# A change to a kernel

A Trainium2 kernel in Tile. Each change is traced through the code before it is run; then its result is given, and at the end why.

## The inputs

From the reference program:

~~~python
kernel_name = 'mk_perceiver_d1_seqx_r2_420c5b'
~~~

The reference program's inputs, by name, type and shape:

~~~text
x: float32 [8, 64, 512]
ctx_1024: float32 [8, 1601, 512]
L0_xattn_Wq: float32 [512, 512]
L0_xattn_Wk: float32 [512, 512]
L0_xattn_Wv: float32 [512, 512]
L0_xattn_gru_wih: float32 [1536, 512]
L0_xattn_gru_whh: float32 [1536, 512]
L0_xattn_gru_bih: float32 [1536]
L0_xattn_gru_bhh: float32 [1536]
L0_xattn_slot_norm_w: float32 [512]
L0_xattn_input_norm_w: float32 [512]
L0_attn_Wqkv: float32 [1536, 512]
L0_attn_bqkv: float32 [1536]
L0_attn_Wo: float32 [512, 512]
L0_attn_bo: float32 [512]
L0_ffn_router_w: float32 [512, 8]
L0_ffn_router_b: float32 [8]
L0_ffn_routed_w1: float32 [8, 512, 256]
L0_ffn_routed_w3: float32 [8, 512, 256]
L0_ffn_routed_w2: float32 [8, 256, 512]
L0_ffn_shared_w1: float32 [2, 512, 256]
L0_ffn_shared_w3: float32 [2, 512, 256]
L0_ffn_shared_w2: float32 [2, 256, 512]
~~~

## The kernel

This version passes the check below.

~~~python
from contextlib import ExitStack
import concourse.bass as bass
import concourse.tile as tile
from concourse import mybir
from concourse.bass import ts
from concourse.masks import make_identity
from concourse._compat import with_exitstack
F32 = mybir.dt.float32
I32 = mybir.dt.int32
AF = mybir.ActivationFunctionType
ALU = mybir.AluOpType
AX = mybir.AxisListType
P = 128
D = 512
DC = D // P
B, S = 8, 64
NPAIR = B * S // P
M = 1601
MT = 12
TAIL = M - MT * P
NMT = MT + 1
ITERS = 3
HEADS, HD = 16, 32
E, E_SH, HF = 8, 2, 256
TOP = 2
DX = D + 2
NB_MOST = 12
NB = (TOP * B * S + E * (P - 1)) // P
RSQRT_SEED = 0x5F3759DF
GW = 4 * P
GROUPS = tuple((lo, min(lo + GW, M)) for lo in range(0, M, GW))
NG = M // GW
@with_exitstack
def perceiver_kernel(
    ctx: ExitStack,
    tc: tile.TileContext,
    x, ctxp, wq, wk, wv, wihT, whhT, bih, bhh, snw, inw,
    wqkvT, bqkv, woT, bo,
    rw, rb, w1, w3, w2, sw1, sw3, sw2,
    out,
):
    nc = tc.nc
    const = ctx.enter_context(tc.tile_pool(name="const", bufs=1))
    big = ctx.enter_context(tc.tile_pool(name="big", bufs=1))
    small = ctx.enter_context(tc.tile_pool(name="small", bufs=3))
    ps = ctx.enter_context(tc.tile_pool(name="ps", bufs=4, space=bass.MemoryType.PSUM))
    dram = ctx.enter_context(
        tc.tile_pool(name="dram", bufs=1, space=bass.MemoryType.DRAM)
    )
    phase = ctx.enter_context(ExitStack())
    def phase_pool(name):
        phase.close()
        return phase.enter_context(tc.tile_pool(name=name, bufs=1, reuse_waits="tile"))
    SLOTS = {"w": (7, NPAIR * DX), "nat": (5, 4 * D), "ctxT": (5, 4 * D)}
    def chunk(name, tag="w"):
        bufs, width = SLOTS[tag]
        return big.tile([P, width], F32, tag=tag, name=name, bufs=bufs)
    def chunk3(name, tag="w", a=DC):
        return chunk(name, tag)[:, :2048].rearrange("p (a f) -> p a f", a=a)
    def bank(name, tag="ring"):
        return ps.tile([P, 512], F32, tag=tag, name=name)
    copies = [0]
    def evacuate(dst, src):
        copies[0] += 1
        if copies[0] % 2:
            nc.vector.tensor_copy(dst, src)
        else:
            nc.scalar.copy(dst, src)
    def rsqrt(dst, v, n, name):
        nc.vector.tensor_scalar(
            dst.bitcast(I32), v.bitcast(I32), 1, None, ALU.logical_shift_right
        )
        nc.vector.tensor_scalar(
            dst.bitcast(I32), dst.bitcast(I32), -1.0, float(RSQRT_SEED), ALU.mult, ALU.add
        )
        t = small.tile([P, 2 * NMT], F32, tag="newton", name=f"newton_{name}")[:, :n]
        for _ in range(3):
            nc.vector.tensor_mul(t, dst, dst)
            nc.vector.scalar_tensor_tensor(t, t, -0.5, v, ALU.mult, ALU.mult)
            nc.vector.scalar_tensor_tensor(dst, t, 1.5, dst, ALU.add, ALU.mult)
    ident = const.tile([P, P], F32, name="ident")
    make_identity(nc, ident)
    def transpose4(src, name, rows=P, tag="ring"):
        pt = bank(f"tr_{name}", tag).rearrange("p (c m) -> p c m", c=DC)
        for c in range(DC):
            nc.tensor.transpose(pt[:, c, :rows], src[:rows, ts(c, P)], ident[:rows, :rows])
        return pt[:, :, :rows]
    xall = const.tile([P, NPAIR, D], F32, name="xall")
    def queue(dst, src):
        return tc.keep_in_program_order(nc.sync.dma_start(dst, src))
    def load_w(src, j, name, eng=None, dst=None):
        t = chunk3(name) if dst is None else dst
        issue = eng if eng is queue else eng.dma_start
        issue(t, src[:, ts(j, 512)].rearrange("(c p) f -> p c f", p=P))
        return t
    wq_s, wk_s = chunk3("wq", "nat"), chunk3("wk", "nat")
    for c in range(DC):
        nc.scalar.dma_start(wq_s[:, c, :], wq[ts(c, P), :])
        queue(wk_s[:, c, :], wk[ts(c, P), :])
    snw_s = const.tile([P, DC], F32, name="snw_s")
    inw_s = const.tile([P, DC], F32, name="inw_s")
    with nc.allow_non_contiguous_dma(reason="two short vectors onto partitions"):
        nc.gpsimd.dma_start(snw_s, snw.rearrange("(c p) -> p c", p=P))
        nc.gpsimd.dma_start(inw_s, inw.rearrange("(c p) -> p c", p=P))
    queue(xall, x.rearrange("(t p) d -> p t d", p=P))
    qscale = const.tile([P, DC], F32, name="qscale")
    nc.vector.tensor_scalar_mul(qscale, inw_s, float(D) ** -0.5)
    rw_s = const.tile([P, DC, E], F32, name="rw_s")
    nc.gpsimd.dma_start(rw_s, rw.rearrange("(c p) e -> p c e", p=P))
    wih_s = [chunk3("wih_0"), chunk3("wih_1")]
    wvv = load_w(wv, 0, "wv", queue)
    load_w(wihT, 0, "wih_0", queue, wih_s[0])
    rb_b = const.tile([P, E], F32, name="rb_b")
    nc.gpsimd.dma_start(rb_b, rb.partition_broadcast(P))
    ones = const.tile([P, 1], F32, name="ones")
    nc.gpsimd.memset(ones, 1.0)
    def matmul4(dst, lhsT, rhs, start=True, stop=True):
        for c in range(DC):
            nc.tensor.matmul(
                dst, lhsT=lhsT(c), rhs=rhs(c),
                start=start and c == 0, stop=stop and c == DC - 1,
            )
    pw = [bank(f"pwqk_{dc}") for dc in range(DC)]
    for c in range(DC):
        for dc in range(DC):
            nc.tensor.matmul(
                pw[dc], lhsT=wq_s[:, c, ts(dc, P)], rhs=wk_s[:, c, :],
                start=c == 0, stop=c == DC - 1,
            )
    def layernorm(src, name, n=1):
        mv = small.tile([P, NPAIR, 2], F32, tag="mv", name=f"mv_{name}")
        for i in range(n):
            st = small.tile([P, 6], F32, tag="bnst", name=f"bnst_{name}_{i}")
            nc.vector.bn_stats(st, src[:, i, :])
            nc.vector.bn_aggr(mv[:, i, :], st)
        v = small.tile([P, NPAIR], F32, tag="lnv", name=f"lnv_{name}")[:, :n]
        r = small.tile([P, NPAIR], F32, tag="lnr", name=f"lnr_{name}")[:, :n]
        nc.vector.tensor_scalar_add(v, mv[:, :n, 1], 1e-5)
        rsqrt(r, v, n, f"ln_{name}")
        return mv, r
    def normalised(dst, src, mv, r, i):
        nc.vector.tensor_scalar(
            dst, src, mv[:, i, 0:1], r[:, i : i + 1], ALU.subtract, ALU.mult
        )
    mv0, r0 = layernorm(xall, "in", NPAIR)
    kept = [
        [
            dram.tile([P, DC * (hi - lo)], F32, name=f"kept_{b}_{g}")
            for g, (lo, hi) in enumerate(GROUPS)
        ]
        for b in range(B)
    ]
    rms_of, inv_of = {}, {}
    lead = [(t, it) for t in (0, 2) for it in range(ITERS)]
    trail = [(t, it) for t in (1, 3) for it in range(ITERS)]
    stages = [("X", lead[0]), ("X", trail[0]), ("Y", lead[0])]
    for n in range(1, len(lead)):
        stages += [("X", lead[n]), ("Y", trail[n - 1]), ("X", trail[n]), ("Y", lead[n])]
    stages.append(("Y", trail[-1]))
    HW = 2 * D
    tiles = {}
    places = {"nat": [], "ctxT": []}
    held = {"tail": 0, "tailT": 0}
    plan = {tag: [] for tag in (*places, *held)}
    BUFS = {"tail": 2, "tailT": 2}
    def widen(tag, n):
        for i in range(n):
            c = chunk(f"ring_{tag}_{len(tiles)}_{i}", tag)
            places[tag] += [c[:, :HW], c[:, HW : 2 * HW]]
    for pos, (half, (t, it)) in enumerate(stages):
        if half == "Y" or it == 0:
            for k in range(MT // 2):
                for j in range(2):
                    plan["nat"].append((pos, ("row", half, t, it, j, k)))
            for j in range(2):
                plan["tail"].append((pos, ("row", half, t, it, j, MT // 2)))
        if half == "X":
            kind = "col" if it else "made"
            for g in range(NG):
                for ch in range(2):
                    for j in range(2):
                        plan["ctxT"].append((pos, (kind, half, t, it, j, g, ch)))
            for j in range(2):
                plan["tailT"].append((pos, (kind, half, t, it, j, NG)))
    def by_chunk(ct):
        return ct.rearrange("p (c m) -> p c m", m=GW)
    def tail_columns(name):
        return big.tile(
            [P, DC * TAIL], F32, tag="tailT", name=f"pT_{name}", bufs=BUFS["tailT"]
        )
    def load(tag, key):
        kind, half, t, it, j, k = key[:6]
        b, name = 2 * t + j, f"{2 * t + j}_{k}_{half}{it}"
        if tag == "ctxT":
            ct = places[tag].pop(0)
            queue(ct, kept[b][k][:, ts(key[6], HW)])
            tiles[key] = ct
        elif tag == "tailT":
            held[tag] += 1
            ct = tail_columns(name)
            queue(ct, kept[b][k])
            tiles[key] = ct
        elif tag == "nat":
            c = places[tag].pop(0)
            src = ctxp[b, : MT * P, :].rearrange("(p i) d -> p i d", i=MT)
            queue(c.rearrange("p (a f) -> p a f", a=2), src[:, 2 * k : 2 * k + 2, :])
            tiles[key] = c
        else:
            held[tag] += 1
            tl = big.tile([P, D], F32, tag="tail", name=f"tail_{name}", bufs=BUFS["tail"])
            queue(tl[:TAIL], ctxp[b, MT * P :, :])
            tiles[key] = tl
    def pump():
        while True:
            ready = [
                (q[0][0], tag) for tag, q in plan.items()
                if q and q[0][1][0] != "made"
                and (places[tag] if tag in places else held[tag] < BUFS[tag])
            ]
            if not ready:
                return
            tag = min(ready)[1]
            load(tag, plan[tag].pop(0)[1])
    def made(tag, t, j, *which):
        key = ("made", "X", t, 0, j, *which)
        n = next(i for i, (_, k) in enumerate(plan[tag]) if k == key)
        assert all(k[0] == "made" for _, k in plan[tag][:n])
        plan[tag].pop(n)
        if tag in places:
            ct = places[tag].pop(0)
        else:
            held[tag] += 1
            ct = tail_columns(f"{2 * t + j}_a")
        tiles[key] = ct
        return ct
    def done(tag, *tiles):
        if tag in places:
            places[tag] += tiles
        else:
            held[tag] -= len(tiles)
        pump()
    def row_tile(half, t, it, j, i):
        c = tiles[("row", half, t, it, j, i // 2)]
        return c[:, ts(i % 2, D)] if i < MT else c[:TAIL]
    def row_used(half, t, it, j, i):
        c = tiles[("row", half, t, it, j, i // 2)]
        if i == MT:
            done("tail", c)
        elif i % 2:
            done("nat", c)
    def prepare(t):
        ss = small.tile([P, NMT, 2], F32, tag="pss", name=f"pss_{t}", bufs=4)
        nc.gpsimd.memset(ss, 0.0)
        for g, (lo, hi) in enumerate(GROUPS):
            for j in range(2):
                b = 2 * t + j
                if g < NG:
                    ct = [made("ctxT", t, j, g, ch) for ch in range(2)]
                    parts = [by_chunk(c) for c in ct]
                else:
                    ct = [made("tailT", t, j, g)]
                    c3 = ct[0].rearrange("p (c m) -> p c m", c=DC)
                    parts = [c3[:, ts(ch, 2), :] for ch in range(2)]
                for i in range(lo // P, (hi + P - 1) // P):
                    src = row_tile("X", t, 0, j, i)
                    k = src.shape[0]
                    pt = transpose4(src, f"p_{b}_{i}", k, "gate")
                    cols = slice(i * P - lo, i * P - lo + k)
                    nc.vector.tensor_copy(parts[0][:, :, cols], pt[:, :2, :])
                    nc.scalar.copy(parts[1][:, :, cols], pt[:, 2:, :])
                    nc.scalar.activation(
                        src, src, AF.Square, accum_out=ss[:k, i, j : j + 1]
                    )
                    row_used("X", t, 0, j, i)
                for ch, c in enumerate(ct):
                    dst = kept[b][g][:, ts(ch, HW)] if g < NG else kept[b][g]
                    nc.gpsimd.dma_start(dst, c)
            yield g
        v = small.tile([P, NMT, 2], F32, tag="pv", name=f"pv_{t}", bufs=2)
        nc.vector.tensor_scalar(v, ss, 1.0 / D, 1e-6, ALU.mult, ALU.add)
        ri = const.tile([P, NMT, 2], F32, name=f"inv_{t}")
        flat = "p i j -> p (i j)"
        rsqrt(ri.rearrange(flat), v.rearrange(flat), 2 * NMT, f"p_{t}")
        rms = const.tile([P, NMT, 2], F32, name=f"rms_{t}")
        nc.vector.tensor_mul(rms, v, ri)
        inv_of[t], rms_of[t] = ri, rms
    bq_t = const.tile([P, 3 * HEADS], F32, name="bq_t")
    b_i = const.tile([P, 3 * D], F32, name="b_i")
    b_hn = const.tile([P, D], F32, name="b_hn")
    nc.gpsimd.dma_start(b_i, bih.partition_broadcast(P))
    nc.gpsimd.dma_start(b_hn, bhh[2 * D :].partition_broadcast(P))
    work = phase_pool("slot_work")
    widen("nat", SLOTS["nat"][0] - 2)
    widen("ctxT", SLOTS["ctxT"][0])
    pump()
    load_w(wihT, 1, "wih_1", queue, wih_s[1])
    wih_2 = []
    for c, tag in enumerate(("r", "z", "sT", "quT")):
        w = work.tile([P, D], F32, tag=tag, name=f"wih_2_{c}", bufs=1 if c < 2 else 2)
        queue(w, wihT[ts(c, P), 2 * D :])
        wih_2.append(w)
    wqk = chunk3("wqk")
    for dc in range(DC):
        if dc % 2:
            nc.vector.tensor_scalar_mul(wqk[:, dc, :], pw[dc], snw_s[:, dc : dc + 1])
        else:
            nc.scalar.mul(wqk[:, dc, :], pw[dc], snw_s[:, dc : dc + 1])
    b_h = work.tile([P, NMT * P], F32, tag="wide", name="b_h", bufs=3)[:, : 2 * D]
    nc.gpsimd.dma_start(b_h, bhh[: 2 * D].partition_broadcast(P))
    nc.vector.tensor_add(b_i[:, : 2 * D], b_i[:, : 2 * D], b_h)
    slots_of, sT_of = {}, {}
    def attend(t, it, first=lambda g: None, behind_q=lambda: None):
        n = f"{t}_{it}"
        slots = slots_of[t]
        sT = work.tile([P, DC, P], F32, tag="sT", name=f"sT_{n}", bufs=2)
        nc.vector.tensor_copy(sT, transpose4(slots, f"s_{n}"))
        sT_of[t] = sT
        ss = small.tile([P, 1], F32, tag="sss", name=f"sss_{n}")
        q = work.tile([P, D], F32, tag="nat", name=f"q_{n}", bufs=2)
        nc.scalar.activation(q, slots, AF.Square, accum_out=ss)
        nc.vector.tensor_scalar(ss, ss, 1.0 / D, 1e-6, ALU.mult, ALU.add)
        ri = small.tile([P, 1], F32, tag="sri", name=f"sri_{n}")
        pq = bank(f"pq_{n}")
        matmul4(pq, lambda c: sT[:, c, :], lambda c: wqk[:, c, :])
        behind_q()
        nc.scalar.copy(q, pq)
        rsqrt(ri, ss, 1, f"s_{n}")
        qT = work.tile([P, DC, P], F32, tag="quT", name=f"qT_{n}", bufs=2)
        nc.vector.tensor_mul(
            qT, transpose4(q, f"q_{n}"), qscale.unsqueeze(2).to_broadcast([P, DC, P])
        )
        raw = work.tile([P, NMT * P], F32, tag="wide", name=f"raw_{n}", bufs=3)
        for g, (lo, hi) in enumerate(GROUPS):
            first(g)
            sc = bank(f"sc_{n}_{g}")[:, : hi - lo]
            kind = "col" if it else "made"
            for c in range(DC):
                ct = [
                    tiles[(kind, "X", t, it, j, g, *((c // 2,) if g < NG else ()))]
                    for j in range(2)
                ]
                for j in range(2):
                    cols = (
                        by_chunk(ct[j])[:, c % 2, :] if g < NG
                        else ct[j].rearrange("p (c m) -> p c m", c=DC)[:, c, :]
                    )
                    nc.tensor.matmul(
                        sc[j * S : (j + 1) * S, :], lhsT=qT[:, c, ts(j, S)], rhs=cols,
                        start=c == 0, stop=c == DC - 1,
                    )
                if g < NG and c % 2:
                    done("ctxT", *ct)
                elif g == NG and c == DC - 1:
                    done("tailT", *ct)
            nc.scalar.mul(raw[:, lo:hi], sc, ri)
        e = work.tile([P, NMT * P], F32, tag="wide", name=f"e_{n}", bufs=3)
        mx = small.tile([P, 2 * NMT], F32, tag="mx", name=f"mx_{n}")
        sm = small.tile([P, 2 * NMT], F32, tag="sm", name=f"sm_{n}")
        inv = inv_of[t].rearrange("p i j -> p (i j)")
        rms = rms_of[t].rearrange("p i j -> p (i j)")
        part = work.tile([P, P], F32, tag="part", name=f"part_{n}", bufs=2)
        def softmax(lo):
            hi = min(lo + 4, NMT)
            k = P if lo < MT else TAIL
            pt = bank(f"tr_e_{n}_{lo}")[:k, : (hi - lo) * P]
            for i in range(lo, hi):
                nc.tensor.transpose(pt[:, ts(i - lo, P)], raw[:, i * P : i * P + k], ident)
            yield
            r, w = slice(2 * lo, 2 * hi), 2 * (hi - lo)
            def rows3(v):
                return v.rearrange("p (r k) -> p r k", k=S)
            def wide(v):
                return v[:k, r].unsqueeze(2).to_broadcast([k, w, S])
            ee = rows3(e[:k, lo * P : hi * P])
            mxr, smr = mx[:k, r], sm[:k, r]
            nc.vector.reduce_max(mxr, rows3(pt), axis=AX.X)
            nc.vector.tensor_sub(ee, rows3(pt), wide(mx))
            nc.vector.tensor_mul(ee, ee, wide(inv))
            nc.scalar.activation(ee, ee, AF.Exp)
            nc.vector.reduce_sum(smr, ee, axis=AX.X)
            nc.vector.reciprocal(smr, smr)
            nc.vector.tensor_mul(smr, smr, inv[:k, r])
            nc.vector.tensor_mul(ee, ee, wide(sm))
            prod = raw[:k, lo * P : hi * P]
            nc.gpsimd.tensor_mul(rows3(prod), ee, wide(rms))
            if hi - lo > 1:
                nc.gpsimd.tensor_add(prod[:, : 2 * P], prod[:, : 2 * P], prod[:, 2 * P :])
                one = part if lo == 0 else prod[:, :P]
                nc.gpsimd.tensor_add(one, prod[:, :P], prod[:, P : 2 * P])
            if lo:
                nc.gpsimd.tensor_add(part[:k], part[:k], prod[:, :P])
        for lo in (0, 4):
            for _ in softmax(lo):
                pass
        late = [softmax(lo) for lo in range(8, NMT, 4)]
        return (e.rearrange("p (i k) -> p i k", k=P), part), late
    def recur(t, it, js=(0, 1, 2), banks=None):
        n = f"{t}_{it}"
        if banks is None:
            banks = [bank(f"{g}_{n}", "gate") for g in ("pr", "pz", "phn", "pxn")]
        for j in js:
            matmul4(
                banks[j], lambda c: sT_of[t][:, c, :], lambda c: whh_s[j][:, c, :],
                stop=j == 2,
            )
        return banks
    def update(t, it, att, banks=None, late=()):
        n = f"{t}_{it}"
        e, part = att
        slots = slots_of[t]
        H = D // 2
        pu, rs = bank(f"pu_{n}"), bank(f"rs_{n}")
        for i in range(NMT):
            k = P if i < MT else TAIL
            for j in range(2):
                nc.tensor.matmul(
                    pu[j * S : (j + 1) * S, :],
                    lhsT=e[:k, i, ts(j, S)], rhs=row_tile("Y", t, it, j, i),
                    start=i == 0, stop=i == MT,
                )
                row_used("Y", t, it, j, i)
        tc.keep_in_program_order(
            nc.tensor.matmul(rs[:, :1], lhsT=part, rhs=ones, start=True, stop=True)
        )
        pr, pz, phn, pxn = banks or recur(t, it)
        cs = small.tile([P, 1], F32, tag="cs", name=f"cs_{n}")
        nc.vector.tensor_scalar_add(cs, rs[:, :1], 1e-6)
        nc.vector.reciprocal(cs, cs)
        upd = work.tile([P, D], F32, tag="nat", name=f"upd_{n}", bufs=2)
        nc.vector.tensor_scalar_mul(upd[:, :H], pu[:, :H], cs)
        nc.scalar.mul(upd[:, H:], pu[:, H:], cs)
        for part_of_it in late:
            next(part_of_it)
        uT = work.tile([P, DC, P], F32, tag="quT", name=f"uT_{n}", bufs=2)
        tr_u = transpose4(upd, f"u_{n}")
        half = DC // 2
        nc.vector.tensor_copy(uT[:, :half], tr_u[:, :half])
        nc.scalar.copy(uT[:, half:], tr_u[:, half:])
        for part_of_it in late:
            for _ in part_of_it:
                pass
        for j, pg in enumerate((pr, pz, pxn)):
            matmul4(
                pg, lambda c: uT[:, c, :], lambda c: wvi[j][:, c, :], start=j == 2
            )
        r = work.tile([P, D], F32, tag="r", name=f"r_{n}")
        z = work.tile([P, D], F32, tag="z", name=f"z_{n}")
        new = work.tile([P, D], F32, tag="slots", name=f"slots_{t}_{it + 1}", bufs=4)
        nc.vector.tensor_add(new, phn, b_hn)
        nc.vector.tensor_add(r, pr, b_i[:, :D])
        nc.scalar.activation(r, r, AF.Tanh, scale=0.5)
        nc.vector.tensor_add(z, pz, b_i[:, D : 2 * D])
        nc.scalar.activation(z, z, AF.Tanh, scale=0.5)
        nc.vector.scalar_tensor_tensor(new, r, 1.0, new, ALU.add, ALU.mult)
        nc.vector.scalar_tensor_tensor(r, new, 0.5, pxn, ALU.mult, ALU.add)
        nc.vector.tensor_add(r, r, b_i[:, 2 * D :])
        nc.scalar.activation(r, r, AF.Tanh)
        nc.vector.tensor_sub(new, slots, r)
        nc.vector.scalar_tensor_tensor(new, z, 1.0, new, ALU.add, ALU.mult)
        nc.vector.scalar_tensor_tensor(new, new, 0.5, r, ALU.mult, ALU.add)
        slots_of[t] = new
        if it == ITERS - 1:
            add = nc.vector if (t, it) == trail[-1] else nc.gpsimd
            add.tensor_add(xall[:, t, :], xall[:, t, :], new)
    wvi = [chunk3(f"wvi_{j}") for j in range(3)]
    whh_s, wvi_done = [], []
    def fold_values(j):
        for dc in range(DC):
            pw = bank(f"pwvi_{j}_{dc}")
            matmul4(
                pw, lambda c: wvv[:, c, ts(dc, P)],
                lambda c: wih_s[j][:, c, :] if j < 2 else wih_2[c],
            )
            nc.scalar.mul(wvi[j][:, dc, :], pw, inw_s[:, dc : dc + 1])
    def start_group(g):
        if g % 2:
            return
        for n in (g, g + 1):
            next(columns)
            if g == 0 and not wvi_done:
                fold_values(n)
        if g == 0 and not wvi_done:
            whh_s.extend(load_w(whhT, j, f"whh_{j}", queue) for j in range(2))
        if g:
            for _ in columns:
                pass
    att, begun, late = {}, {}, ()
    for pos, (half, (t, it)) in enumerate(stages[:-1]):
        if pos == 1:
            fold_values(2)
            wvi_done.append(True)
            whh_s.append(load_w(whhT, 2, "whh_2", queue))
        if half == "Y":
            update(t, it, att.pop(t), begun.pop((t, it), None), late)
            late = ()
            continue
        if it == 0:
            slots_of[t] = work.tile([P, D], F32, tag="slots", name=f"slots_{t}_0", bufs=4)
            normalised(slots_of[t], xall[:, t, :], mv0, r0, t)
            columns = prepare(t)
            if pos == 0:
                widen("nat", 2)
                pump()
            att[t], late = attend(t, it, start_group)
            if stages[pos + 1][0] == "X":
                for part_of_it in late:
                    for _ in part_of_it:
                        pass
                late = ()
            continue
        other = stages[pos + 1][1]
        begun[other] = recur(*other, (0, 2))
        att[t], late = attend(t, it, behind_q=lambda: recur(*other, (1,), begun[other]))
    NI = 8
    A = 4
    scale = float(HD) ** -0.5
    bq_n = work.tile([P, P], F32, tag="part", name="bq_n", bufs=2)[: 3 * HEADS]
    bq_n = bq_n.rearrange("n (q c) -> n q c", q=4)
    for q in range(4):
        queue(bq_n[:, q, :], bqkv.rearrange("(n c) -> n c", c=HD))
    wqkv_s = [
        load_w(wqkvT, j, f"wqkv_{j}", queue, chunk3(f"wqkv_{j}", "ctxT")) for j in range(3)
    ]
    wo_s = load_w(woT, 0, "wo", queue, chunk3("wo", "ctxT"))
    pb = bank("tr_bq")
    nc.tensor.transpose(
        pb[:, : 3 * HEADS], bq_n.rearrange("n q c -> n (q c)"), ident[: 3 * HEADS, : 3 * HEADS]
    )
    nc.vector.tensor_copy(bq_t, pb[:, : 3 * HEADS])
    heads_of, vn_of, psc_of, po_of = {}, {}, {}, {}
    def attn_qkv(t, mv, r, i, tag):
        hx = work.tile([P, D], F32, tag="nat", name=f"ha_{t}", bufs=2)
        normalised(hx, xall[:, t, :], mv, r, i)
        hT = work.tile([P, DC, P], F32, tag="quT", name=f"haT_{t}", bufs=2)
        nc.scalar.copy(hT, transpose4(hx, f"ha_{t}"))
        heads = chunk(f"heads_{t}", tag)
        tr = []
        for j in range(3):
            pp = bank(f"pqkv_{t}_{j}")
            matmul4(pp, lambda c: hT[:, c, :], lambda c: wqkv_s[j][:, c, :])
            blk = work.tile([P, D], F32, tag="slots", name=f"qkvT_{t}_{j}", bufs=4)
            nc.vector.transpose(blk, pp)
            re = heads[:, ts(j, D)].rearrange("p (i g a) -> p i g a", i=NI, a=A)
            bias = bq_t[:, ts(j, HEADS)].unsqueeze(2).unsqueeze(3)
            nc.gpsimd.tensor_add(
                re.rearrange("p i g a -> p g i a"),
                blk.rearrange("p (g i a) -> p g i a", g=HEADS, a=A),
                bias.to_broadcast([P, HEADS, NI, A]),
            )
            tr.append(re.rearrange("p i g a -> p i (g a)"))
        pv = bank(f"pv_{t}").rearrange("p (i c) -> p i c", i=4)
        for ip in range(4):
            nc.tensor.transpose(
                pv[:, ip, :], tr[2][:, 2 * ip : 2 * ip + 2, :].rearrange("p i s -> p (i s)"),
                ident,
            )
        if t % 2 == 0:
            wide = work.tile([P, NMT * P], F32, tag="wide", name=f"vn_{t}", bufs=3)
            vn_of[t], vn_of[t + 1] = (
                wide[:, ts(h, D)].rearrange("p (i c) -> p i c", i=4) for h in range(2)
            )
        nc.scalar.copy(vn_of[t], pv)
        heads_of[t] = tr
    def attn_scores(tp):
        psc = [
            bank(f"psc_{tp}_{q}", "gate").rearrange("p (i t) -> p i t", t=64) for q in range(4)
        ]
        for h in range(2):
            qT, kT, _ = heads_of[2 * tp + h]
            for i in range(NI):
                for q in range(4):
                    r = slice(q * 32, (q + 1) * 32)
                    nc.tensor.matmul(
                        psc[q][h * 64 : h * 64 + 64, i, :],
                        lhsT=qT[r, i, :], rhs=kT[r, i, :], start=True, stop=True,
                    )
        psc_of[tp] = psc
    def attn_softmax(tp):
        psc = psc_of[tp]
        po = po_of[tp] = [
            bank(f"po_{tp}_{par}").rearrange("p (h s) -> p h s", h=2) for par in range(2)
        ]
        for q in range(4):
            mx = small.tile([P, NI], F32, tag="amx", name=f"amx_{tp}_{q}", bufs=2)
            nc.vector.reduce_max(mx, psc[q], axis=AX.X)
            e = work.tile([P, NI, 64], F32, tag="sT", name=f"ae_{tp}_{q}", bufs=2)
            nc.vector.tensor_sub(e, psc[q], mx.unsqueeze(2).to_broadcast([P, NI, 64]))
            nc.scalar.activation(e, e, AF.Exp, scale=scale)
            sm = small.tile([P, NI], F32, tag="asm", name=f"asm_{tp}_{q}", bufs=2)
            nc.vector.reduce_sum(sm, e, axis=AX.X)
            nc.vector.reciprocal(sm, sm)
            nc.vector.tensor_mul(e, e, sm.unsqueeze(2).to_broadcast([P, NI, 64]))
            pt = bank(f"pat_{tp}_{q}").rearrange("p (i s) -> p i s", i=4)
            for ip in range(4):
                nc.tensor.transpose(
                    pt[:, ip, :],
                    e[:, 2 * ip : 2 * ip + 2, :].rearrange("p i s -> p (i s)"),
                    ident,
                )
            eT = work.tile([P, 4, P], F32, tag="nat", name=f"aeT_{tp}_{q}", bufs=2)
            nc.scalar.copy(eT, pt)
            for ip in range(4):
                for h in range(2):
                    for par in range(2):
                        r = slice(par * 64, par * 64 + 64)
                        nc.tensor.matmul(
                            po[par][q * 32 : q * 32 + 32, h, ts(ip, 64)],
                            lhsT=vn_of[2 * tp + h][r, ip, ts(q, 32)],
                            rhs=eT[r, ip, ts(h, 64)],
                            start=True, stop=True,
                        )
    def attn_out(tp):
        po = po_of[tp]
        for h in range(2):
            t = 2 * tp + h
            oT = work.tile([P, HEADS, 4, 2, A], F32, tag="slots", name=f"oT_{t}", bufs=4)
            for par in range(2):
                copy = (nc.vector.tensor_copy, nc.scalar.copy)[par]
                copy(
                    oT[:, :, :, par, :].rearrange("p g i a -> p i g a"),
                    po[par][:, h, :].rearrange("p (i g a) -> p i g a", i=4, a=A),
                )
            on = work.tile([P, D], F32, tag="nat", name=f"on_{t}", bufs=2)
            nc.vector.transpose(on, oT.rearrange("p g i r a -> p (g i r a)"))
            onT = work.tile([P, DC, P], F32, tag="quT", name=f"onT_{t}", bufs=2)
            nc.scalar.copy(onT, transpose4(on, f"on_{t}"))
            pp = bank(f"pwo_{t}")
            matmul4(pp, lambda c: onT[:, c, :], lambda c: wo_s[:, c, :])
            nc.vector.tensor_add(xall[:, t, :], pp, xall[:, t, :])
    NT = NPAIR * P
    HC = HF // P
    lg = const.tile([P, NPAIR, E], F32, name="lg")
    def load_expert(n, tags, wa, wb, wc, behind=lambda inst: inst):
        up = chunk3(f"up_{n}", tags[0])
        behind(queue(up[:, :, :HF], wa.rearrange("(c p) f -> p c f", p=P)))
        queue(up[:, :, HF:], wb.rearrange("(c p) f -> p c f", p=P))
        dn = chunk(f"dn_{n}", tags[1])[:, : HC * D].rearrange("p (c f) -> p c f", c=HC)
        queue(dn, wc.rearrange("(c p) f -> p c f", p=P))
        return up, dn
    def ffn_norm(tp):
        mv, r = layernorm(xall[:, 2 * tp : 2 * tp + 2, :], f"ffn_{tp}", 2)
        for h in range(2):
            t = 2 * tp + h
            normalised(rows_h[:, t, :D], xall[:, t, :], mv, r, h)
            nc.scalar.copy(hT[:, :, ts(t, P)], transpose4(rows_h[:, t, :D], f"hf_{t}"))
            nc.gpsimd.tensor_copy(rows_of[1][:, t, :D], rows_h[:, t, :D])
        for h in range(2):
            t = 2 * tp + h
            pl = bank(f"pl_{t}")
            matmul4(pl[:, :E], lambda c: hT[:, c, ts(t, P)], lambda c: rw_s[:, c, :])
            nc.vector.tensor_add(lg[:, t, :], pl[:, :E], rb_b)
    def gated(dst, th, pa, pb):
        nc.scalar.activation(th, pa, AF.Tanh, scale=0.5)
        nc.vector.scalar_tensor_tensor(th, th, 1.0, pa, ALU.add, ALU.mult)
        nc.vector.scalar_tensor_tensor(dst, th, 0.5, pb, ALU.mult, ALU.mult)
    def shared_up(e, tp, tags):
        up = shared[e][0]
        n = f"s{e}_{tp}"
        cols = ts(tp, 2 * P)
        g = chunk(f"g_{n}", tags[1])[:, :D] if tags[1] in SLOTS else work.tile(
            [P, D], F32, tag=tags[1], name=f"g_{n}", bufs=3
        )
        g = g.rearrange("p (c m) -> p c m", c=HC)
        for hc in range(HC):
            pab = bank(f"pab_{n}_{hc}")
            pa, pb = pab[:, : 2 * P], pab[:, 2 * P :]
            matmul4(pa, lambda c: up[:, c, ts(hc, P)], lambda c: hT[:, c, cols])
            matmul4(pb, lambda c: up[:, c, ts(HC + hc, P)], lambda c: hT[:, c, cols])
            th = work.tile([P, D], F32, tag=tags[0], name=f"th_{n}_{hc}")[:, : 2 * P]
            gated(g[:, hc, :], th, pa, pb)
        return g
    def shared_down(e, tp, g, at=lambda add: add()):
        dn = shared[e][1]
        for h in range(2):
            t = 2 * tp + h
            py = bank(f"py_s{e}_{tp}_{h}")
            for hc in range(HC):
                nc.tensor.matmul(
                    py, lhsT=g[:, hc, ts(h, P)], rhs=dn[:, hc, :],
                    start=hc == 0, stop=hc == HC - 1,
                )
            at(lambda t=t, py=py: tc.keep_in_program_order(
                nc.vector.tensor_add(xall[:, t, :], py, xall[:, t, :])
            ))
    mv, r = layernorm(xall[:, :2, :], "att_01", 2)
    attn_qkv(0, mv, r, 0, "w")
    attn_qkv(1, mv, r, 1, "ctxT")
    update(*trail[-1], att.pop(trail[-1][0]))
    attn_scores(0)
    mv, r = layernorm(xall[:, 2:3, :], "att_2")
    attn_qkv(2, mv, r, 0, "nat")
    bo_b = big.tile([P, D], F32, tag="tail", name="bo_b", bufs=BUFS["tail"])
    queue(bo_b, bo.partition_broadcast(P))
    for t in range(3):
        nc.gpsimd.tensor_add(xall[:, t, :], xall[:, t, :], bo_b)
    xbuf = dram.tile([NB * P, DX], F32, name="xbuf")
    back = dram.tile([TOP * NPAIR * P, D], F32, name="back")
    zeros = chunk("zeros")[:, :DX]
    nc.gpsimd.memset(zeros, 0.0)
    nc.gpsimd.memset(zeros[:, D : D + 1].bitcast(I32), TOP * NPAIR * P)
    tc.keep_in_program_order(nc.gpsimd.dma_start(
        xbuf.rearrange("(b p) d -> p b d", p=P),
        zeros.unsqueeze(1).to_broadcast([P, NB, DX]),
    ))
    hT = chunk3("hT")
    rows_of = []
    for i in range(TOP):
        rows = chunk(f"rows_{i}")[:, : NPAIR * DX].rearrange("p (t d) -> p t d", d=DX)
        nc.gpsimd.iota(
            rows[:, :, D].bitcast(I32), pattern=[[P, NPAIR]], base=i * NPAIR * P,
            channel_multiplier=1,
        )
        rows_of.append(rows)
    rows_h = rows_of[0]
    shared = [
        load_expert(f"s{e}", ("w", "nat"), sw1[e], sw3[e], sw2[e]) for e in range(E_SH)
    ]
    room = big.tile([P, D], F32, tag="tail", name="room", bufs=BUFS["tail"])
    taken = [0]
    def part_of(*shape):
        n = shape[0] * shape[-1] if len(shape) > 1 else shape[0]
        lo = taken[0]
        taken[0] += n
        v = room[:, lo : lo + n]
        return v.rearrange("p (t e) -> p t e", e=shape[-1]) if len(shape) > 1 else v
    before, every, numbers = part_of(P), part_of(P), part_of(NB)
    rank, base = part_of(NPAIR, E), part_of(NPAIR, E)
    sums = [part_of(E + E) for _ in range(4)]
    nc.gpsimd.memset(room, 0.0)
    nc.gpsimd.memset(before, 1.0)
    nc.gpsimd.affine_select(
        out=before, in_=before, compare_op=ALU.is_ge, fill=0.0, base=-1,
        pattern=[[1, P]], channel_multiplier=-1,
    )
    nc.gpsimd.memset(every, 1.0)
    for n in range(NB):
        nc.gpsimd.memset(numbers[:, n : n + 1], float(n))
    for e in range(E):
        nc.gpsimd.memset(rank[:, :, e : e + 1], float(E - e))
    attn_softmax(0)
    mv, r = layernorm(xall[:, 3:4, :], "att_3")
    attn_qkv(3, mv, r, 0, "nat")
    nc.gpsimd.tensor_add(xall[:, 3, :], xall[:, 3, :], bo_b)
    attn_scores(1)
    attn_out(0)
    attn_softmax(1)
    ffn_norm(0)
    attn_out(1)
    g_00 = shared_up(0, 0, ("z", "nat"))
    ffn_norm(1)
    work = phase_pool("ffn_work")
    def const_tile(shape, name, dtype=F32):
        return work.tile(shape, dtype, tag=name, name=name)
    def e_tile(name):
        return const_tile([P, NPAIR, E], name)
    def row(name, dtype=F32):
        return const_tile([P, NPAIR], name, dtype)
    def wide(v):
        return v.unsqueeze(2).to_broadcast([P, NPAIR, E])
    hot, top = [], []
    left = lg
    for i in range(TOP):
        m = row(f"top{i}")
        nc.vector.reduce_max(m, left, axis=AX.X)
        o = e_tile(f"hot{i}")
        nc.vector.tensor_tensor(o, left, wide(m), ALU.is_equal)
        nc.vector.tensor_mul(o, o, rank)
        first = row(f"first{i}")
        nc.vector.reduce_max(first, o, axis=AX.X)
        nc.vector.tensor_tensor(o, o, wide(first), ALU.is_equal)
        hot.append(o)
        top.append(m)
        if i == 0:
            left = e_tile("left")
            nc.vector.scalar_tensor_tensor(left, o, -3.0e38, lg, ALU.mult, ALU.add)
    picked = e_tile("picked")
    nc.vector.tensor_add(picked, hot[0], hot[1])
    sums_00 = []
    shared_down(0, 0, g_00, sums_00.append)
    pc = bank("counts")
    flat = "p t e -> p (t e)"
    nc.tensor.matmul(
        pc[:, : NPAIR * E], lhsT=before, rhs=picked.rearrange(flat), start=True, stop=True
    )
    nc.tensor.matmul(
        pc[:, NPAIR * E : 2 * NPAIR * E], lhsT=every, rhs=picked.rearrange(flat),
        start=True, stop=True,
    )
    tot = e_tile("tot")
    nc.vector.tensor_copy(tot.rearrange(flat), pc[:, NPAIR * E : 2 * NPAIR * E])
    for t in range(1, NPAIR):
        nc.vector.tensor_add(base[:, t, :], base[:, t - 1, :], tot[:, t - 1, :])
    count = const_tile([P, E], "count")
    nc.vector.tensor_add(count, base[:, NPAIR - 1, :], tot[:, NPAIR - 1, :])
    blocks = sums[0][:, E:]
    nc.vector.tensor_scalar(blocks, count, 0.0, None, ALU.is_gt)
    for n in range(1, NT // P):
        nc.vector.scalar_tensor_tensor(
            blocks, count, float(n * P), blocks, ALU.is_gt, ALU.add
        )
    for i, shift in enumerate((1, 2, 4)):
        nc.vector.tensor_add(
            sums[i + 1][:, E:], sums[i][:, E:], sums[i][:, E - shift : 2 * E - shift]
        )
    end, begin = sums[3][:, E:], sums[3][:, E - 1 : 2 * E - 1]
    owner = const_tile([P, NB, E], "owner")
    nc.vector.tensor_tensor(
        owner, end.unsqueeze(1).to_broadcast([P, NB, E]),
        numbers.unsqueeze(2).to_broadcast([P, NB, E]), ALU.is_le,
    )
    own = const_tile([P, NB], "own")
    nc.vector.reduce_sum(own, owner, axis=AX.X)
    nc.vector.tensor_scalar(own, own, float(E - 1), None, ALU.min)
    own_i = const_tile([P, NB], "own_i", I32)
    nc.vector.tensor_copy(own_i, own)
    used = const_tile([P, 1], "used", I32)
    nc.vector.tensor_copy(used, end[:, E - 1 :])
    nc.vector.tensor_add(base.rearrange(flat), base.rearrange(flat), pc[:, : NPAIR * E])
    nc.vector.scalar_tensor_tensor(
        base, begin.unsqueeze(1).to_broadcast([P, NPAIR, E]), float(P), base,
        ALU.mult, ALU.add,
    )
    place = []
    for i in range(TOP):
        nc.vector.tensor_mul(hot[i], hot[i], base)
        at = row(f"at{i}")
        nc.vector.reduce_sum(at, hot[i], axis=AX.X)
        at_i = row(f"place{i}", I32)
        nc.vector.tensor_copy(at_i, at)
        place.append(at_i)
    g1, g2 = (rows[:, :, D + 1] for rows in rows_of)
    nc.vector.tensor_sub(g2, top[1], top[0])
    nc.scalar.activation(g2, g2, AF.Exp)
    nc.vector.tensor_scalar_add(g1, g2, 1.0)
    nc.vector.reciprocal(g1, g1)
    nc.vector.tensor_mul(g2, g2, g1)
    sent = []
    for t in range(NPAIR):
        for i in range(TOP):
            at = bass.IndirectOffsetOnAxis(ap=place[i][:, t : t + 1], axis=0)
            s = nc.gpsimd.indirect_dma_start(
                out=xbuf[:], out_offset=at, in_=rows_of[i][:, t, :], in_offset=None
            )
            if sent:
                tc.declare_no_dep(s.ins, group="sent", reason="rows of distinct places")
            tc.add_to_no_dep_group("sent", s.ins)
            sent.append(s)
    def behind(inst, those, reason="rows of the blocks"):
        for s in those:
            tc.add_manual_dep(
                inst.ins, s.ins.name,
                mybir.DependencyInfo(
                    mybir.DependencyClass.Sync, mybir.DependencyReason.DATA
                ),
                reason=reason,
            )
    def behind_sent(inst):
        behind(inst, sent)
    for add in sums_00:
        add()
    def block_up(n):
        xb = work.tile([P, DX], F32, tag="xb", name=f"xb_{n}", bufs=6)
        behind_sent(nc.gpsimd.dma_start(xb, xbuf[ts(n, P), :]))
        e = nc.sync.value_load(own_i[0:1, n : n + 1], min_val=0, max_val=E - 1)
        up, dn = load_expert(
            f"b{n}", ("ctxT", ("nat", "w")[n % 2]), *(w[bass.ds(e, 1)].rearrange("o d f -> (o d) f") for w in (w1, w3, w2)),
            *([behind_sent] if n == 1 else []),
        )
        xT = work.tile([P, DC, P], F32, tag="xT", name=f"xT_{n}", bufs=3)
        evacuate(xT, transpose4(xb[:, :D], f"xb_{n}"))
        pab = bank(f"pab_{n}", "gate")
        matmul4(pab, lambda c: xT[:, c, :], lambda c: up[:, c, :])
        th = work.tile([P, HF], F32, tag="thb", name=f"th_{n}", bufs=2)
        g = work.tile([P, HF], F32, tag="gb", name=f"g_{n}", bufs=2)
        gated(g, th, pab[:, :HF], pab[:, HF:])
        return xb, g, dn
    def block_down(n, xb, g, dn):
        pt = bank(f"tr_g_{n}")[:, :HF].rearrange("p (c m) -> p c m", c=HC)
        for c in range(HC):
            nc.tensor.transpose(pt[:, c, :], g[:, ts(c, P)], ident)
        gT = work.tile([P, HC, P], F32, tag="gT", name=f"gT_{n}", bufs=2)
        nc.vector.tensor_copy(gT, pt)
        py = bank(f"py_{n}", "gate")
        for c in range(HC):
            nc.tensor.matmul(
                py, lhsT=gT[:, c, :], rhs=dn[:, c, :], start=c == 0, stop=c == HC - 1
            )
        y = work.tile([P, D], F32, tag="y", name=f"y_{n}", bufs=3)
        nc.scalar.mul(y, py, xb[:, D + 1 :])
        s = nc.gpsimd.indirect_dma_start(
            out=back[:], in_=y, in_offset=None,
            out_offset=bass.IndirectOffsetOnAxis(ap=xb[:, D : D + 1].bitcast(I32), axis=0),
            bounds_check=TOP * NPAIR * P - 1, oob_is_err=False,
        )
        if n < NB_MOST:
            if returned:
                tc.declare_no_dep(s.ins, group="returned", reason="rows of distinct places")
            tc.add_to_no_dep_group("returned", s.ins)
            returned.append(s)
    returned = []
    later = []
    for e, tp in ((0, 1), (1, 0), (1, 1)):
        later.append((e, tp, shared_up(e, tp, ("th", "g"))))
        if e == 0:
            shared_down(*later.pop())
    def run_blocks(lo, hi):
        up_next = block_up(lo)
        for n in range(lo, hi):
            now = up_next
            if n + 1 < hi:
                up_next = block_up(n + 1)
            block_down(n, *now)
    run_blocks(0, 4)
    _, (total,) = nc.values_load_multi_w_load_instructions(
        used[0:1, 0:1], min_val=E, max_val=NB, bass_reorder=False
    )
    run_blocks(4, NB_MOST)
    with tc.If(total > NB_MOST):
        run_blocks(NB_MOST, NB)
    for part in later:
        shared_down(*part)
    for t in (1, 0, 3, 2):
        y2 = chunk(f"back_{t}", "ctxT")[:, : TOP * D].rearrange("p (i d) -> p i d", i=TOP)
        behind(
            queue(y2, back.rearrange("(i t p) d -> p t i d", t=NPAIR, p=P)[:, t]),
            returned, "results of the blocks",
        )
        parts = [y2[:, 0, :]]
        if t % 2:
            parts.append(y2[:, 1, :])
        else:
            nc.gpsimd.tensor_add(y2[:, 0, :], y2[:, 0, :], y2[:, 1, :])
        for y in parts:
            tc.keep_in_program_order(
                nc.vector.tensor_add(xall[:, t, :], xall[:, t, :], y)
            )
        nc.scalar.dma_start(out[ts(t, P), :], xall[:, t, :])
def kernel(**inputs):
    import numpy as np
    import concourse.bacc as bacc
    from concourse.bass_utils import run_bass_kernel_spmd as run
    given = {k: np.asarray(v) for k, v in inputs.items()}
    xa = {k[len("L0_xattn_"):]: v for k, v in given.items() if k.startswith("L0_xattn_")}
    at = {k[len("L0_attn_"):]: v for k, v in given.items() if k.startswith("L0_attn_")}
    ff = {k[len("L0_ffn_"):]: v for k, v in given.items() if k.startswith("L0_ffn_")}
    def by_kind(w):
        return np.moveaxis(w.reshape(HEADS, 3, HD, -1), 1, 0).reshape(w.shape)
    arrays = {
        "x": given["x"].reshape(B * S, D),
        "ctxp": given["ctx_1024"],
        "wq": xa["Wq"], "wk": xa["Wk"], "wv": xa["Wv"],
        "wihT": xa["gru_wih"].T, "whhT": xa["gru_whh"].T,
        "bih": xa["gru_bih"], "bhh": xa["gru_bhh"],
        "snw": xa["slot_norm_w"], "inw": xa["input_norm_w"],
        "wqkvT": by_kind(at["Wqkv"]).T, "bqkv": by_kind(at["bqkv"]),
        "woT": at["Wo"].T, "bo": at["bo"],
        "rw": ff["router_w"], "rb": ff["router_b"],
        "w1": ff["routed_w1"], "w3": ff["routed_w3"], "w2": ff["routed_w2"],
        "sw1": ff["shared_w1"], "sw3": ff["shared_w3"], "sw2": ff["shared_w2"],
    }
    arrays = {k: np.ascontiguousarray(v) for k, v in arrays.items()}
    nc = bacc.Bacc("TRN2", target_bir_lowering=False, num_devices=1)
    args = [
        nc.dram_tensor(f"in_{k}", v.shape, mybir.dt.from_np(v.dtype), kind="ExternalInput").ap()
        for k, v in arrays.items()
    ]
    out = nc.dram_tensor("out", (B * S, D), F32, kind="ExternalOutput").ap()
    with tile.TileContext(nc) as tc:
        perceiver_kernel(tc, *args, out)
    r = run(nc, [{f"in_{k}": v for k, v in arrays.items()}], core_ids=[0])
    return np.asarray(r.results[0]["out"]).reshape(B, S, D)
~~~

## The check

Each version is built for the chip and then run in the instruction-level simulator with its race detector on. The run must end, and the outputs must be finite and agree with the reference within bounds. A version can fail by a data race, a semaphore race, a deadlock, NaN or inf, wrong values, a read of memory that it has not written, or a refusal by the build. The simulator fills memory that was never written with NaN and refuses most reads of bytes that still belong to an earlier tile. Tile gives a tile its slot at its first write; tiles of one tag take their slots in the order in which the code first writes them, while other ready work may be reordered; a deadlock over slots is found when the kernel is built.

## Change 1, to the kernel above

~~~diff
--- before.py
+++ after.py
@@ -159,28 +159,32 @@
     stages.append(("Y", trail[-1]))
     HW = 2 * D
     tiles = {}
-    places = {"nat": [], "ctxT": []}
+    places, tag_of = [], {}
     held = {"tail": 0, "tailT": 0}
-    plan = {tag: [] for tag in (*places, *held)}
+    plan = {tag: [] for tag in ("ring", *held)}
     BUFS = {"tail": 2, "tailT": 2}
     def widen(tag, n):
         for i in range(n):
             c = chunk(f"ring_{tag}_{len(tiles)}_{i}", tag)
-            places[tag] += [c[:, :HW], c[:, HW : 2 * HW]]
+            for h in range(2):
+                places.append((tag, c[:, ts(h, HW)]))
+                tag_of[id(places[-1][1])] = tag
     for pos, (half, (t, it)) in enumerate(stages):
-        if half == "Y" or it == 0:
-            for k in range(MT // 2):
+        kind = "col" if it else "made"
+        for g in range(NG):
+            for k in range(2):
                 for j in range(2):
-                    plan["nat"].append((pos, ("row", half, t, it, j, k)))
-            for j in range(2):
+                    if half == "Y" or it == 0:
+                        key = ("row", half, t, it, j, 2 * g + k)
+                        plan["ring"].append((pos, key))
+            for ch in range(2):
+                for j in range(2):
+                    if half == "X":
+                        plan["ring"].append((pos, (kind, half, t, it, j, g, ch)))
+        for j in range(2):
+            if half == "Y" or it == 0:
                 plan["tail"].append((pos, ("row", half, t, it, j, MT // 2)))
-        if half == "X":
-            kind = "col" if it else "made"
-            for g in range(NG):
-                for ch in range(2):
-                    for j in range(2):
-                        plan["ctxT"].append((pos, (kind, half, t, it, j, g, ch)))
-            for j in range(2):
+            if half == "X":
                 plan["tailT"].append((pos, (kind, half, t, it, j, NG)))
     def by_chunk(ct):
         return ct.rearrange("p (c m) -> p c m", m=GW)
@@ -188,56 +192,63 @@
         return big.tile(
             [P, DC * TAIL], F32, tag="tailT", name=f"pT_{name}", bufs=BUFS["tailT"]
         )
+    def place(last=False):
+        n = next(i for i, (tag, _) in enumerate(places) if tag == "nat" or not last)
+        return places.pop(n)[1]
     def load(tag, key):
         kind, half, t, it, j, k = key[:6]
         b, name = 2 * t + j, f"{2 * t + j}_{k}_{half}{it}"
-        if tag == "ctxT":
-            ct = places[tag].pop(0)
-            queue(ct, kept[b][k][:, ts(key[6], HW)])
-            tiles[key] = ct
-        elif tag == "tailT":
+        if tag == "ring":
+            ct = place((half, (t, it)) == stages[-1])
+        if tag == "tailT":
             held[tag] += 1
             ct = tail_columns(name)
             queue(ct, kept[b][k])
-            tiles[key] = ct
-        elif tag == "nat":
-            c = places[tag].pop(0)
+        elif tag == "tail":
+            held[tag] += 1
+            ct = big.tile([P, D], F32, tag="tail", name=f"tail_{name}", bufs=BUFS["tail"])
+            queue(ct[:TAIL], ctxp[b, MT * P :, :])
+        elif kind == "col":
+            queue(ct, kept[b][k][:, ts(key[6], HW)])
+        else:
             src = ctxp[b, : MT * P, :].rearrange("(p i) d -> p i d", i=MT)
-            queue(c.rearrange("p (a f) -> p a f", a=2), src[:, 2 * k : 2 * k + 2, :])
-            tiles[key] = c
-        else:
-            held[tag] += 1
-            tl = big.tile([P, D], F32, tag="tail", name=f"tail_{name}", bufs=BUFS["tail"])
-            queue(tl[:TAIL], ctxp[b, MT * P :, :])
-            tiles[key] = tl
+            queue(ct.rearrange("p (a f) -> p a f", a=2), src[:, 2 * k : 2 * k + 2, :])
+        tiles[key] = ct
+    def next_load(tag):
+        free = len(places) if tag == "ring" else BUFS[tag] - held[tag]
+        for n, (pos, key) in enumerate(plan[tag]):
+            if n >= free:
+                return None
+            if pos == len(stages) - 1 and tag == "ring":
+                if all(slot != "nat" for slot, _ in places):
+                    return None
+            if key[0] != "made":
+                return pos, tag, n
+        return None
     def pump():
         while True:
-            ready = [
-                (q[0][0], tag) for tag, q in plan.items()
-                if q and q[0][1][0] != "made"
-                and (places[tag] if tag in places else held[tag] < BUFS[tag])
-            ]
+            ready = [r for r in map(next_load, plan) if r]
             if not ready:
                 return
-            tag = min(ready)[1]
-            load(tag, plan[tag].pop(0)[1])
+            _, tag, n = min(ready)
+            load(tag, plan[tag].pop(n)[1])
     def made(tag, t, j, *which):
         key = ("made", "X", t, 0, j, *which)
         n = next(i for i, (_, k) in enumerate(plan[tag]) if k == key)
         assert all(k[0] == "made" for _, k in plan[tag][:n])
         plan[tag].pop(n)
-        if tag in places:
-            ct = places[tag].pop(0)
+        if tag == "ring":
+            ct = place()
         else:
             held[tag] += 1
             ct = tail_columns(f"{2 * t + j}_a")
         tiles[key] = ct
         return ct
-    def done(tag, *tiles):
-        if tag in places:
-            places[tag] += tiles
+    def done(tag, *those):
+        if tag == "ring":
+            places.extend((tag_of[id(c)], c) for c in those)
         else:
-            held[tag] -= len(tiles)
+            held[tag] -= len(those)
         pump()
     def row_tile(half, t, it, j, i):
         c = tiles[("row", half, t, it, j, i // 2)]
@@ -247,7 +258,7 @@
         if i == MT:
             done("tail", c)
         elif i % 2:
-            done("nat", c)
+            done("ring", c)
     def prepare(t):
         ss = small.tile([P, NMT, 2], F32, tag="pss", name=f"pss_{t}", bufs=4)
         nc.gpsimd.memset(ss, 0.0)
@@ -255,7 +266,7 @@
             for j in range(2):
                 b = 2 * t + j
                 if g < NG:
-                    ct = [made("ctxT", t, j, g, ch) for ch in range(2)]
+                    ct = [made("ring", t, j, g, ch) for ch in range(2)]
                     parts = [by_chunk(c) for c in ct]
                 else:
                     ct = [made("tailT", t, j, g)]
@@ -291,7 +302,7 @@
     nc.gpsimd.dma_start(b_hn, bhh[2 * D :].partition_broadcast(P))
     work = phase_pool("slot_work")
     widen("nat", SLOTS["nat"][0] - 2)
-    widen("ctxT", SLOTS["ctxT"][0])
+    widen("ctxT", SLOTS["nat"][0] - 2)
     pump()
     load_w(wihT, 1, "wih_1", queue, wih_s[1])
     wih_2 = []
@@ -299,6 +310,7 @@
         w = work.tile([P, D], F32, tag=tag, name=f"wih_2_{c}", bufs=1 if c < 2 else 2)
         queue(w, wihT[ts(c, P), 2 * D :])
         wih_2.append(w)
+    widen("ctxT", SLOTS["ctxT"][0] - SLOTS["nat"][0] + 2)
     wqk = chunk3("wqk")
     for dc in range(DC):
         if dc % 2:
@@ -349,7 +361,7 @@
                         start=c == 0, stop=c == DC - 1,
                     )
                 if g < NG and c % 2:
-                    done("ctxT", *ct)
+                    done("ring", *ct)
                 elif g == NG and c == DC - 1:
                     done("tailT", *ct)
             nc.scalar.mul(raw[:, lo:hi], sc, ri)
~~~

### Trace

Step 1. The diff, hunk by hunk.
- `places` becomes one list of (tag, half) pairs, `tag_of` maps `id` to tag, and plans "nat" and "ctxT" merge into "ring". `widen` appends halves `c[:, ts(h, HW)]`.
- The plan loop interleaves, per g, four row keys and four column keys (`made` or `col`). Tails stay separate.
- `place(last)` picks a half. `load` is regrouped, and `next_load` lets a load pass pending `made` entries if `n < free`. `pump`, `made` and `done` follow.
- `row_used`, `prepare` and `attend` say "ring".
- `widen("ctxT", 3)` comes before the first pump, and `widen("ctxT", 2)` after the `wih_2` loads.

Step 2. Shapes and names. SLOTS gives "nat" and "ctxT" the same width, 4*D = 2048 floats. `ts(0,1024)` and `ts(1,1024)` are the old halves. `by_chunk` on 1024 columns with m=512 gives c=2, and `p (a f)` with a=2 gives 512, so either tag serves either use. The two ctxT calls name tiles with `len(tiles)`: 0 first, then 10 after the pump, so names differ. Slots total 3+2 for each tag against 5 bufs, wq and wk holding two of nat first. No bytes are added.

Step 3. Does `tag_of[id(c)]` always find its object? `places[-1][1]` is the stored object. `place` returns that same object, and `tiles[key] = ct` keeps it; no entry is deleted, so no id is recycled. `row_used` passes `c` and `attend` passes `ct` straight from `tiles`, not a slice. Closed.

Step 4. Is the later `place = []` a trap? It rebinds the name that `load` and `made` see. The last caller of `pump` is `update(*trail[-1], ...)`, which precedes the routing code that assigns it. No harm.

Step 5. First pump. Twelve halves, plan R4 M4 R4 M4 R4 M4 (R row, M made). Group 0 rows load, free 8. Group 1 rows have n=4 against 8,7,6,5, so all load, free 4. The next row has n=8 and stops. Two tails load. `widen` adds 4 and later 4 more, free 12; that pump loads group 2 rows with n=8 against 12..9, leaving free 8 and M12.

Step 6. Stage 0 by hand. `made` for g=0, j=0 pops ch0; ch1 then has only M(ch0,j1) ahead, so the assert `all(k[0] == "made" ...)` holds, and rows of g are already gone from the plan. Group 0: pops 4, frees 4, free 8, M8. Group 1, j=0: free 6, M6; each freed row makes 7 > 6 and loads one row of pos 1; j=1 likewise, leaving free 4, M4. Scores of g=0 free 4 (free 8, n=8 stops). Scores of g=1 free 4 more and load group 1 rows of pos 1, free 8. `start_group(2)` pops 4 and frees 4. Scores of g=2 lift free to 12 and load the last four rows. Stage 1 starts with 12 rows and free 8, M12. `made` never finds an empty list, since a load needs `n < free`.

Step 7. Stage 1, then onward. Group 1 and the scores of g=0 and g=1 load 4+4+4 rows of pos 2, free 4, M4. Group 2, j=0: pops 2, free 2, M2; each freed half loads one `col` of pos 3; j=1 pops the two reserved. The end state is 12 rows of pos 2 and 8 columns of pos 3, exactly 20. Stages 2 to 9 have no M, so loads follow the plan order, which equals the use order (rows by i then j, columns by g, c//2, j).

Step 8. Can a `col` load read `kept` before `prepare` writes it? Passing a pending M of pos 1 brings in only columns of pos 3, t=0, whose stores were issued in stage 0, when `for _ in columns: pass` drained the generator. Columns of t=1 sit at pos 5, behind 36 ring entries of pos 2 to 4, more than 20 halves hold, so they cannot pass M of pos 1. For t=2, M is at pos 11 and `col` at pos 15, behind even more. In `tailT`, free is at most 2 and two M entries precede, so `n >= free` stops it; with one M left, held is 1, free is 1, n=1 stops too. The DMA order itself rests on Tile's tracking of the `kept` tiles: the Trainium skill states that only a completion semaphore orders two DMAs, and both accesses are to a Tile DRAM tile in program order.

Step 9. Second preparation. During pos 10 the halves go to R4 of pos 11 with 4 reserved, then R4, then R4: 12 rows and free 8, the same state as stage 1. Stage 11 loads 12 rows of pos 12, then, in group 2, four rows of pos 13; its last scores leave free 4 with M4. Stage 12 frees 12 and loads the remaining 8, giving 12 rows and free 8 for stage 13. Consistent.

Step 10. The end. Do rows of the final stage sit in ctxT when `wqkv_j`, `wo` and `heads_1` need those slots? That would be a cycle: `heads_1` precedes the last `update`. `place((half, (t, it)) == stages[-1])` accepts only "nat", and `next_load` returns None if no nat half is free. All ten nat halves are returned by the end of stage 22, so ten of twelve rows are loaded; the first two row releases bring the eleventh and twelfth before i=10. Everything in ctxT was last read inside the loop. No cycle.

Step 11. Queue order. `queue` keeps loads in program order, and `whh_1` waits for a "w" slot, freed by `fold_values`, which is earlier and needs no later load. nat chunks 3 and 4 are now first written by `made` copies or loads after the `pw` matmuls read wq and wk. Every wait points to an earlier instruction.

Step 12. Engine legality. Columns are still written by `nc.vector.tensor_copy` and `nc.scalar.copy` from PSUM into SBUF, in separate halves; no new operand kind appears, nor any new PSUM bank.

Step 13. Weighing. Counts, keys, reservations and the closing stage all hold. The riskiest new access is a `col` load passing pending `made` entries, closed by `if n >= free: return None` together with the 20 halves. The forecast is a pass; the remaining doubt is slot scheduling at the change from ring tiles to attention weights.

Verdict before the run: it passes the check (chance of passing: 88 in 100).

### Result

The version passed the check. It also gave the right result on a Trainium2 chip.

## Why change 1 passed

A near version deadlocked:

~~~text
DeadlockException: Deadlock detected!
Tile wqkv_0_4345 (needed by I-4346, InstDMACopy from kernel.py::90) is waiting for a slot of tag 'ctxT' of pool 'big' (bufs=5); all of that tag's slots are held by ring_ctxT_0_0_194, ring_ctxT_0_1_195, ring_ctxT_0_2_196, ring_ctxT_10_0_218, ring_ctxT_10_1_219.
If the tiles on a line above must be live at the same time, raise bufs= for their tag or give some of them another tag.
  line 972, in kernel: with tile.TileContext(nc) as tc:
~~~

From that version to this one:

~~~diff
--- before.py
+++ after.py
@@ -160,5 +160,5 @@
     HW = 2 * D
     tiles = {}
-    places = []
+    places, tag_of = [], {}
     held = {"tail": 0, "tailT": 0}
     plan = {tag: [] for tag in ("ring", *held)}
@@ -167,5 +167,7 @@
         for i in range(n):
             c = chunk(f"ring_{tag}_{len(tiles)}_{i}", tag)
-            places.extend([c[:, :HW], c[:, HW : 2 * HW]])
+            for h in range(2):
+                places.append((tag, c[:, ts(h, HW)]))
+                tag_of[id(places[-1][1])] = tag
     for pos, (half, (t, it)) in enumerate(stages):
         kind = "col" if it else "made"
@@ -191,7 +193,12 @@
             [P, DC * TAIL], F32, tag="tailT", name=f"pT_{name}", bufs=BUFS["tailT"]
         )
+    def place(last=False):
+        n = next(i for i, (tag, _) in enumerate(places) if tag == "nat" or not last)
+        return places.pop(n)[1]
     def load(tag, key):
         kind, half, t, it, j, k = key[:6]
         b, name = 2 * t + j, f"{2 * t + j}_{k}_{half}{it}"
+        if tag == "ring":
+            ct = place((half, (t, it)) == stages[-1])
         if tag == "tailT":
             held[tag] += 1
@@ -203,8 +210,6 @@
             queue(ct[:TAIL], ctxp[b, MT * P :, :])
         elif kind == "col":
-            ct = places.pop(0)
             queue(ct, kept[b][k][:, ts(key[6], HW)])
         else:
-            ct = places.pop(0)
             src = ctxp[b, : MT * P, :].rearrange("(p i) d -> p i d", i=MT)
             queue(ct.rearrange("p (a f) -> p a f", a=2), src[:, 2 * k : 2 * k + 2, :])
@@ -215,4 +220,7 @@
             if n >= free:
                 return None
+            if pos == len(stages) - 1 and tag == "ring":
+                if all(slot != "nat" for slot, _ in places):
+                    return None
             if key[0] != "made":
                 return pos, tag, n
@@ -231,5 +239,5 @@
         plan[tag].pop(n)
         if tag == "ring":
-            ct = places.pop(0)
+            ct = place()
         else:
             held[tag] += 1
@@ -239,5 +247,5 @@
     def done(tag, *those):
         if tag == "ring":
-            places.extend(those)
+            places.extend((tag_of[id(c)], c) for c in those)
         else:
             held[tag] -= len(those)
~~~

The riskiest place is the end. `wqkv_0`, `wqkv_1`, `wqkv_2`, `wo` and `heads_1` take all 5 slots of tag "ctxT", and all are written before `update(*trail[-1], ...)` reads the last twelve row halves.

In the near version both loads used `ct = places.pop(0)`, so last-stage rows could sit in "ctxT" chunks. A chunk's slot is freed only after its last reader. The message fits this, though it does not name the rows: `wqkv_0_4345`, needed by I-4346, waits while all five `ring_ctxT` tiles are held. The message does not print the rest of the cycle. Likely `pu` of the last update takes its "ring" bank after the `pqkv` banks, whose matmuls need `wqkv_0`.

The passing version tags each half in `widen`. For the last stage, `place((half, (t, it)) == stages[-1])` accepts only "nat", and `if all(slot != "nat" for slot, _ in places): return None` holds the load back. Ten rows use the ten "nat" halves; the other two reuse the first two released. "ctxT" is last read by stage 22, so its five slots come free.

The deciding rule comes from the check's text and the message: a tile gets its slot at its first write, and tiles of one tag are first written in code order, so no tile may wait for a slot whose release depends on that tile. The near version deadlocked in the build, so no program reached a chip.

The trace in hindsight. Step 10 decided it and names the wait for "ctxT" slots on which the near version deadlocked; it does not give the whole cycle.

Step 6 is false in "lift free to 12": `done` returns two halves at a time and pumps at once, so free goes 8, 10, 8, 10, 8. The four loads still follow.

Step 9 is false in "During pos 10 the halves go to R4 of pos 11": stage 9 frees 12 halves, loads the last 4 rows of pos 10 and that R4, and ends with free 4. Stage 10 loads the other eight rows. Its end state, 12 rows and free 8, is right.

The result settles step 13's doubt about the change from ring tiles to attention weights. Step 8 is inexact in "when `for _ in columns: pass` drained the generator": the four `next(columns)` calls of stage 0 issue the stores, and the drain runs only the code after the loop over groups. Its conclusion stands. Step 8 leans partly on Tile's tracking of `kept`; the simulator and chip passes fit it.

To carry over. When two slot tags are merged into one ring of halves, check at the ring's end which tag's chunks hold the last loads, and whether a tile written before those loads are read needs a slot of that tag.
